# A change to a kernel

A Trainium2 kernel in raw Bass. Each change is traced through the code before it is run; then its result is given, and at the end why.

## The inputs

From the reference program:

~~~python
kernel_name = 'mk_xattn_ffn_d2_seqx_r8_412e62'
~~~

The reference program's inputs, by name, type and shape:

~~~text
x: float32 [8, 128, 256]
ctx_2048: float32 [8, 128, 256]
L0_xattn_encoding: float32 [2, 1, 1, 256, 8]
L0_xattn_Wq: float32 [128, 128]
L0_xattn_bq: float32 [128]
L0_xattn_Wk: float32 [128, 128]
L0_xattn_bk: float32 [128]
L0_xattn_Wv: float32 [128, 128]
L0_xattn_bv: float32 [128]
L0_xattn_Wm: float32 [128, 128]
L0_xattn_bm: float32 [128]
L0_ffn_router_weight: float32 [16, 256]
L0_ffn_e_bias: float32 [16]
L0_ffn_w_up: float32 [16, 256, 128]
L0_ffn_w_down: float32 [16, 128, 256]
L0_ffn_shared_up: float32 [256, 512]
L0_ffn_shared_down: float32 [512, 256]
L1_xattn_Wq: float32 [256, 256]
L1_xattn_Wk: float32 [256, 256]
L1_xattn_Wv: float32 [256, 256]
L1_ffn_W: float32 [256, 256]
L1_ffn_bias: float32 [256]
L1_ffn_rw1: float32 [64, 256]
L1_ffn_rb1: float32 [64]
L1_ffn_rw2: float32 [32, 64]
L1_ffn_rb2: float32 [32]
L1_ffn_A: float32 [16, 16, 256]
L1_ffn_B: float32 [16, 256, 16]
L1_ffn_gates: float32 [16]
~~~

## The kernel

This version passes the check below. Parts that the changes do not touch are left out, as marked.

~~~python
from contextlib import ExitStack
import numpy as np
import concourse.bass as bass
from concourse import mybir
F32 = mybir.dt.float32
BF16 = mybir.dt.bfloat16
I32 = mybir.dt.int32
ALU = mybir.AluOpType
ACT = mybir.ActivationFunctionType
AX_X = mybir.AxisListType.X
P = 128
NB = 8
# ... lines 13 to 24 left out
NE = 16
INTER = 128
SHARED = 512
NCH = NE + SHARED // INTER
# ... lines 29 to 34 left out
TILES = 2 * TOK // P + NE - 1
TILE_PAIRS = (TILES + 1) // 2
# ... lines 37 to 41 left out
        self.eng, self.sem, self.base, self.n = eng, sem, 0, 0
    def then(self, ins):
        self.n += 1
        ins.then_inc(self.sem, 1)
        self.eng.wait_ge(self.sem, self.base + self.n)
# ... lines 47 to 51 left out
def build(nc, t, out):
    with ExitStack() as ctx:
        def sb(name, shape, dt=F32):
            return ctx.enter_context(nc.sbuf_tensor(name, shape, dt))
        def sem(name):
            return ctx.enter_context(nc.semaphore(name))
        psum = ctx.enter_context(nc.psum_tensor("psum", [P, 8, 512], F32))
# ... lines 59 to 104 left out
        before = sb("before", [P, P], BF16)
# ... lines 106 to 115 left out
        weight = sb("weight", [P, 2, NB])
# ... lines 117 to 120 left out
        top = [sb(f"top{i}", [P, NB]) for i in range(2)]
# ... lines 122 to 185 left out
        y_free = sem("y_free")
# ... lines 187 to 198 left out
        owner_ready = sem("owner_ready")
# ... lines 200 to 211 left out
        k_out = [sem(f"k_out{i}") for i in range(NB)]
        k_fill = sem("k_fill")
        t_full = sem("t_full")
        t_done = sem("t_done")
        u_full = sem("u_full")
        w_done = sem("w_done")
        r_done = sem("r_done")
        s_done = sem("s_done")
        d_full = sem("d_full")
        y_out = sem("y_out")
        y_stored = [sem(f"y_stored{i}") for i in range(OUT_DEPTH)]
        gathered = [sem(f"gathered{i}") for i in range(NB)]
        xt_full = sem("xt_full")
        xt_free = sem("xt_free")
        wm_full = sem("wm_full")
        lg_full = sem("lg_full")
        lg_taken = sem("lg_taken")
        hot_ready = sem("hot_ready")
# ... lines 230 to 235 stand in the diff
        experts_added = sem("experts_added")
        dve_step = sem("dve_step")
        pool_step = sem("pool_step")
        def misc(u):
            return psum[:, 4 + (u % 3 if u < A_END else u % 2), :]
        def exp_buf(k):
            return psum[:, 2 * (k % 2):2 * (k % 2) + 2, :]
        def pv_bank(i):
            return psum[:, 6 + i, :]
        def ffn_x(b):
            return (qstk if b < NB // 2 else kstk)[2][:].rearrange("p k n -> p (k n)").bitcast(F32)[
                :, (b % 4) * D:(b % 4 + 1) * D]
        def f32_of(stack):
            return stack[:].rearrange("p k n -> p (k n)").bitcast(F32)
        def tile_x(n):
            k = n % IN_DEPTH
            return prob[k // 2][:, (k % 2) * 2 * D:(k % 2 + 1) * 2 * D]
        def tile_xT(n):
# ... lines 254 to 279 left out
        def owners_on(engine):
            return nc.values_load_multi_w_load_instructions(
                owner_i[0:1, 0:TILES], engines=[engine], min_val=0, max_val=NE - 1, bass_reorder=False,
                skip_runtime_bounds_check_because="counted from zero and clamped to the last expert on chip")[1]
# ... lines 284 to 322 left out
        N_SHARED = NCH - NE
# ... lines 324 to 344 left out
            return first_use(C_FIRST, c_uses, C_STEPS, c_flags, b)
        C_END = c_base(NB)
        D_USES = [("o",), ("dxT", 4), ("dxT", 5), ("dxT", 6), ("dxT", 7), ("dh", 1), ("dlg", 1)]
        def d_index(use):
            return C_END + D_USES.index(use)
        C_KINDS = ([use_[0] for use_ in C_PRO]
                   + [use_[0] for b_ in range(NB) for spot_ in range(2 * C_STEPS) for use_ in c_uses(spot_, *c_flags(b_))]
                   + [use_[0] for use_ in D_USES])
        def until(kinds, u):
            return len([x for x in C_KINDS[0:u - B_END + 1] if x in kinds])
        def wait_freed(eng, u):
            kind = C_KINDS[u - B_END]
            if kind == "v":
                eng.wait_ge(v_copied, until(("v",), u))
            elif kind == "xT":
                eng.wait_ge(x_copied, until(("xT",), u))
            else:
                eng.wait_ge(misc_free, B_END + until(("q", "qT", "o", "dxT", "dh", "dlg"), u))
        def xt_bank(b):
# ... lines 364 to 370 stand in the diff
            return 96 * (b // SETS + 1) + 16 * (b % SETS == 0)
        def ones_of(eng, par):
            halves = vt[par][:].rearrange("m a (g t j) r -> m (a g) t j r", g=2, t=2)
            eng.memset(halves[:, :, 0, :, 24:25], 1.0)
            eng.memset(halves[:, :, 1, :, 17:18], 1.0).then_inc(pv_free, 1)
        def add_factors(eng):
            eng.tensor_tensor(qk[:], rope_ab[:, 0], rope_ab[:, 1], ALU.add).then_inc(qk_ready, 1)
        def take_rest(eng, par):
            eng.tensor_tensor(qk_rest[:], qk[:], parts[par][:, :, 0, :], ALU.subtract).then_inc(rest_done, 1)
        def take_third(eng, par, tens=slice(0, 2)):
            eng.tensor_tensor(parts[par][:, tens, 2, :], qk_rest[:, tens, :], parts[par][:, tens, 1, :], ALU.subtract
                              ).then_inc(lo_done, 1)
        block = ctx.enter_context(nc.Block())
        @block.sync
        def _(sp):
            def by_channel(par, ten, first, n):
                return scr[par, ten].rearrange("(c t) n -> c t n", t=8)[:, first:first + n, :]
            x_rows = t["x"].rearrange("b p d -> p b d")
            sp.dma_start(xall[:, 0:FIRST, :], x_rows[:, 0:FIRST, :]).then_inc(x_in[0], 16)
# ... lines 390 to 397 left out
            def write_queries(src, par, done):
                for part, (first, n) in enumerate(((0, 3), (3, 2), (5, 1))):
                    sp.dma_start(by_channel(par, 0, first, n), src[:, part:part + 1, :].broadcast_to((P, n, D))
# ... lines 401 to 410 left out
            def first_to_dram():
                src = parts[0]
                sp.wait_ge(hi_done, 1)
                sp.dma_start(by_channel(0, 0, 0, 3), src[:, 0, 0:1, :].broadcast_to((P, 3, D))).then_inc(parts_out[0], 16)
                sp.dma_start(by_channel(0, 1, 0, 4)[:, 0:4:3, :], src[:, 1, 0:1, :].broadcast_to((P, 2, D))
# ... lines 416 to 418 left out
                sp.dma_start(by_channel(0, 0, 3, 2), src[:, 0, 1:2, :].broadcast_to((P, 2, D))).then_inc(parts_out[0], 16)
                sp.dma_start(by_channel(0, 1, 1, 4)[:, 0:4:3, :], src[:, 1, 1:2, :].broadcast_to((P, 2, D))
# ... lines 421 to 463 left out
            sp.dma_start(by_key[:, :, TERMS:8, :].rearrange("b c t n -> c b (t n)"),
                         by_channel(0, 1, TERMS, 2).rearrange("c t n -> c (t n)").unsqueeze(1).broadcast_to((P, NB, 2 * D))
# ... lines 466 to 473 left out
            def keys_c_to_dram(b):
                sp.wait_ge(k_lo, b // 2 + 1)
                for first, n in ((0, 3), (3, 2), (5, 1)):
                    sp.dma_start(by_key[b, :, first:first + n, :], k_parts(b // 2)[:, b % 2, 0:n, :]
                                 ).then_inc(k_out[b], 16)
# ... lines 479 to 493 left out
                sp.wait_ge(parts_c[b], 48)
                for half in range(2):
                    sp.dma_start(qstk[b % SETS][:, 4 * half:4 * half + 4, :], stack_rows(b % SETS, 0, half)
                                 ).then_inc(stack_c[b % SETS][half], 16)
            def load_pair(n):
                if n >= IN_DEPTH:
                    sp.wait_ge(t_full, n - IN_DEPTH + 1)
                sp.dma_start(used(tile_x(n), n).rearrange("p (t d) -> p t d", d=D), pair_rows(sorted_x, n)
                             ).then_inc(tile_in[n % IN_DEPTH], 16)
            def store_pair(n):
                sp.wait_ge(y_out, n + 1)
                sp.dma_start(pair_rows(sorted_y, n), used(tile_y(n), n).rearrange("p (t d) -> p t d", d=D)
                             ).then_inc(y_stored[n % OUT_DEPTH], 16)
            sp.wait_ge(st_full, NB * PAIRS)
            sp.wait_ge(k_scaled, CTX_PAIRS)
            sp.wait_ge(scattered, 16 * 2 * NB)
            for n in range(IN_DEPTH):
                load_pair(n)
            for n in range(TILE_PAIRS):
# ... lines 513 to 521 stand in the diff
                sp.wait_ge(k_out[b], 48)
            sp.wait_ge(k_fill, 16)
            sp.wait_ge(gathered[1], 32)
            for b in range(SETS):
                keys_c_from_dram(b)
            for b in range(NB):
                if b >= SETS:
                    keys_c_from_dram(b)
                queries_c_to_dram(b)
                queries_c_from_dram(b)
            for b in range(NB):
                sp.wait_ge(result, b + 1)
                sp.dma_start(out[b], xall[:, b, :]).then_inc(out_done, 16)
            sp.wait_ge(out_done, 16 * NB)
        @block.tensor
        def _(pe):
            def project(b, w, bank):
                src = xn[b % 2][:] if w == 0 else ctx_all[:, b, :]
                for r in range(2):
# ... lines 541 to 660 left out
                    if b == NB - 1 and spot in (12, 14):
                        turn_x(spot // 2 - 6)
            def transposes(blocks, bank):
                for n, blk in enumerate(blocks):
                    last = nc.tensor.transpose(bank[:, n * P:(n + 1) * P], blk, eye[:])
                last.then_inc(misc_full, 1)
            def up(c, g):
                n = c * N_SHARED + g
                if n >= 2:
                    pe.wait_ge(relu_done, n - 1)
                else:
                    pe.wait_ge(k_raw, n + 1)
                pe.wait_ge(xt_free, 4 * c + 4)
                for f in range(2):
                    last = nc.tensor.matmul(psum[:, n % 2, :], wup[:, f, NE + g, :],
                                            xnT[:, f, c * HALF:(c + 1) * HALF], start=(f == 0), stop=(f == 1))
                last.then_inc(h_full, 1)
            def down(c, g):
                n = c * N_SHARED + g
# ... lines 680 to 688 stand in the diff
                                            start=(g == 0 and j % 2 == 0), stop=(g == N_SHARED - 1),
                                            skip_group_check=True)
                if g == N_SHARED - 1:
                    last.then_inc(y_full, 1)
            def logits(b):
                pe.wait_ge(xt_free, b + 1)
                if b == 0:
                    pe.wait_ge(pv_free, NB + 2)
                for f in range(2):
                    last = nc.tensor.matmul(lg_bank[:, b * NE:(b + 1) * NE], xnT[:, f, b * P:(b + 1) * P], wr[:, f, :],
                                            start=(f == 0), stop=(f == 1))
                last.then_inc(lg_full, 1)
            def rank():
                pe.wait_ge(const_ready, 2)
                pe.wait_ge(hot_ready, 1)
                h16 = hot16[:].rearrange("p b e -> p (b e)")
                nc.tensor.matmul(rank_bank[:, 0:P], before[:], h16, start=True, stop=False, skip_group_check=True)
                for s in range(1, NB):
# ... lines 707 to 712 left out
            def turn_context(p):
                if p >= 2:
                    pe.wait_ge(cT_free, p - 1)
                else:
                    pe.wait_ge(xt_free, NB - 1 + p)
                for n in range(4):
                    last = nc.tensor.transpose(psum[:, 4 + p % 2, n * P:(n + 1) * P],
                                               ctx_all[:, 2 * p + n // 2, (n % 2) * P:(n % 2 + 1) * P], eye[:])
                last.then_inc(cT_full, 1)
            def project_keys(p):
                pe.wait_ge(cT_free, p + 1)
                for t_ in range(2):
                    for f in range(2):
                        last = nc.tensor.matmul(psum[:, p, t_ * D:(t_ + 1) * D],
                                                ctx_all[:, 2 * p + t_, f * P:(f + 1) * P], wc[:, f, D:2 * D],
                                                start=(f == 0), stop=(f == 1))
                last.then_inc(k_full, 1)
            def turn_keys(p):
# ... lines 731 to 736 stand in the diff
                last.then_inc(kT_full, 1)
            pe.wait_ge(ffn_in, FFN_IN)
            for b in range(2, NB - 1):
                turn_x(b)
            for b in range(3):
                logits(b)
            pe.wait_ge(o3_ready, NB)
            output(wm_bank).then_inc(wm_full, 1)
            for b in range(3, NB - 1):
                logits(b)
            turn_x(NB - 1)
            logits(NB - 1)
            pe.wait_ge(w2_in, 16 * 6)
            turn_context(0)
            turn_context(1)
            project_keys(0)
            turn_context(2)
            project_keys(1)
# ... lines 755 to 760 left out
            for n in range(2 * N_SHARED):
                down(n // N_SHARED, n % N_SHARED)
                if n + 2 < 2 * N_SHARED:
                    up((n + 2) // N_SHARED, (n + 2) % N_SHARED)
# ... lines 765 to 827 left out
            def turn(n):
                pe.wait_ge(tile_in[n % IN_DEPTH], 16 * times_of(n % IN_DEPTH, n + 1, IN_DEPTH))
                if n >= 2:
                    pe.wait_ge(t_done, n - 1)
                for t_ in range(len(tiles_of(n))):
                    for f in range(2):
                        last = nc.tensor.transpose(psum[:, 6 + n % 2, (2 * t_ + f) * P:(2 * t_ + f + 1) * P],
                                                   tile_x(n)[:, (2 * t_ + f) * P:(2 * t_ + f + 1) * P], eye[:])
                last.then_inc(t_full, 1)
            def tile_up(n):
                pe.wait_ge(t_done, n + 1)
                pe.wait_ge(w_done, n + 1)
                if n >= 2:
                    pe.wait_ge(r_done, n - 1)
                for t_ in range(len(tiles_of(n))):
                    for f in range(2):
                        last = nc.tensor.matmul(psum[:, n % 2, t_ * P:(t_ + 1) * P],
                                                tile_w(n, t_)[:, f * P:(f + 1) * P],
                                                tile_xT(n)[:, (2 * t_ + f) * P:(2 * t_ + f + 1) * P],
                                                start=(f == 0), stop=(f == 1))
                last.then_inc(u_full, 1)
            def tile_down(n, experts):
                pe.wait_ge(s_done, n + 1)
                if n >= 2:
                    pe.wait_ge(y_out, n - 1)
                for t_, tile in enumerate(tiles_of(n)):
                    w = wdn[:, bass.ds(experts[tile], 1), :].rearrange("p o d -> p (o d)")
# ... lines 855 to 874 stand in the diff
                if n >= 2:
                    wait_freed(pe, u - 2)
                c_use(kind, b, b % 2, misc(u), u)
            pe.wait_ge(r_done, TILE_PAIRS)
            pe.wait_ge(y_out, TILE_PAIRS)
            scores_c(0, 0, 0)
            def slot_c(b0, i, shape):
                b = b0 + 2 * i
                o, m, t2, pqk, late = flags = c_flags(shape)
                n = 0
                for spot in range(2 * C_STEPS):
                    step = spot // 2
                    if spot % 2:
                        pv_c(b, b0 % 2, step)
                    elif step < C_STEPS - 1:
                        scores_c(b, b % SETS, step + 1)
                    elif m:
                        scores_c(b + 1, (b + 1) % SETS, 0)
                    for kind, *what in c_uses(spot, *flags):
# ... lines 894 to 915 left out
            def wide(b):
                if b >= 4:
                    pe.wait_ge(result, b - 3)
                for f in range(2):
                    last = nc.tensor.matmul(psum[:, b % 4, :], xnT[:, f, b * P:(b + 1) * P], wd[:, f, :],
                                            start=(f == 0), stop=(f == 1))
                last.then_inc(wide_done, 1)
            def flip_wxa(b):
# ... lines 924 to 926 left out
                for f in range(2):
                    last = nc.tensor.transpose(psum[:, 6 + b % 2, f * P:(f + 1) * P], wxa[b % 4][:, f * P:(f + 1) * P],
                                               eye[:])
                last.then_inc(wt_full, 1)
            def delta(b):
                pe.wait_ge(wt_done, b + 1)
                for f in range(2):
                    last = nc.tensor.matmul(psum[:, b % 4, 0:D], wxaT[b % 2][:, f, :], wb[:, f, :],
# ... lines 935 to 968 left out
        def _(act):
# ... lines 970 to 994 left out
            def zero_rows(first, n):
                act.dma_start(sorted_x[first * P:(first + n) * P, :].rearrange("(t p) d -> p t d", p=P),
                              zero_row[:].unsqueeze(1).broadcast_to((P, n, D))).then_inc(zeros_out, 16)
# ... lines 998 to 1025 left out
            def activate(c, g):
                n = c * N_SHARED + g
                act.wait_ge(h_full, n + 1)
                nc.scalar.activation(rel[n % 2][:], psum[:, n % 2, :], ACT.Relu).then_inc(relu_done, 1)
# ... lines 1030 to 1037 left out
            act.wait_ge(lg_taken, 1)
            nc.scalar.activation(sc[:], sc[:], ACT.Exp, scale=-1.0).then_inc(sig_ready, 1)
            def square_keys(p):
                act.wait_ge(k_full, p + 1)
                nc.scalar.activation(k_squares(p), psum[:, p, :], ACT.Square).then_inc(k_squared, 1)
                nc.scalar.copy(k_flat(p), psum[:, p, :]).then_inc(k_raw, 1)
            def keys_hi(p):
                if p == 2:
                    act.wait_ge(scattered, 16 * 2 * NB)
                act.wait_ge(kT_full, p + 1)
                nc.scalar.copy(k_parts(p)[:, :, 0, :], psum[:, 4 + p % 2, :].rearrange("p (t n) -> p t n", t=2)
                               ).then_inc(k_hi, 1)
            def keys_mid(p):
                act.wait_ge(k_rest, p + 1)
                nc.scalar.copy(k_parts(p)[:, :, 1, :], qk_rest[:]).then_inc(k_mid, 1)
            def take_weights(n):
                if n >= 2:
                    act.wait_ge(u_full, n - 1)
                for t_, tile in enumerate(tiles_of(n)):
                    w = wup[:, :, bass.ds(experts[tile], 1), :].rearrange("p f o i -> p f (o i)")
                    last = nc.scalar.copy(tile_w(n, t_).rearrange("p (f i) -> p f i", f=2), w)
                last.then_inc(w_done, 1)
            for p in range(CTX_PAIRS):
                act.wait_ge(cT_full, p + 1)
                nc.scalar.copy(ctx_all[:, 2 * p:2 * p + 2, :].rearrange("p t n -> p (t n)"), psum[:, 4 + p % 2, :]
                               ).then_inc(cT_free, 1)
                if p >= 1:
                    square_keys(p - 1)
# ... lines 1066 to 1090 stand in the diff
            def first_parts_c(u, bank, par, gone):
                act.wait_ge(misc_full, u + 1)
                if gone is not None:
                    act.wait_ge(parts_c[gone], 48)
                nc.scalar.copy(parts[par][:, 0, 0, :], bank[:, 0:D]).then_inc(hi_done, 1)
            def second_parts_c(u, par):
                wait_freed(act, u)
                nc.scalar.copy(parts[par][:, 0, 1, :], qk_rest[:, 0, :]).then_inc(mid_done, 1)
            def take_values_c(b, u, bank):
                act.wait_ge(misc_full, u + 1)
                if b >= 2:
                    act.wait_ge(pv_done, NB * QUADS + (b - 1) * C_STEPS)
                nc.scalar.copy(vt[b % 2][:].rearrange("m a h r -> m (a h) r")[:, :, 8:16],
                               bank[:, 0:D].rearrange("m (h d) -> m h d", d=HD)).then_inc(v_copied, 1)
            def take_x_c(u, bank):
                act.wait_ge(misc_full, u + 1)
                nc.scalar.copy(xT1[:], bank[:, 0:D].rearrange("p (f n) -> p f n", f=2)).then_inc(x_copied, 1)
            for n, (kind, b) in enumerate(C_PRO):
                u = B_END + n
# ... lines 1110 to 1159 left out
            def take_wxa(b):
# ... lines 1161 to 1163 left out
                nc.scalar.copy(wxaT[b % 2][:], psum[:, 6 + b % 2, 0:D].rearrange("p (f n) -> p f n", f=2)
# ... lines 1165 to 1173 left out
        def _(pool):
# ... lines 1175 to 1199 left out
            def normalize(b):
                nc.gpsimd.tensor_scalar(xn[b % 2][:], xall[:, b, :], nmean[:, b:b + 1], rstd[:, b:b + 1],
                                        ALU.add, ALU.mult).then_inc(xn_ready, 1)
            def divide(b):
# ... lines 1204 to 1209 left out
                for g in range(2):
                    last = nc.gpsimd.tensor_tensor(
                        o[:, g], cells[:, g, :, 0:2 * HD].rearrange("p n (t d) -> p n t d", d=HD),
                        by[:, g].unsqueeze(3).broadcast_to((P, 8, 2, HD)), ALU.mult)
# ... lines 1214 to 1255 left out
            pool.wait_ge(slots_ready, 1)
# ... lines 1257 to 1264 left out
                pool.wait_ge(k_mid, p + 1)
                nc.gpsimd.tensor_tensor(k_parts(p)[:, :, 2, :], qk_rest[:], k_parts(p)[:, :, 1, :], ALU.subtract
                                        ).then_inc(k_lo, 1)
            def third_c(b):
                pool.wait_ge(mid_done, NB + b + 1)
                take_third(nc.gpsimd, b % 2, 0)
            for r in range(OUT_DEPTH):
                pool.wait_ge(y_stored[r], 16 * times_of(r, TILE_PAIRS, OUT_DEPTH))
            for b in range(6):
                gather(b)
            third_c(0)
            for b in (6, 7):
                gather(b)
            def add_experts(b):
                pool.wait_ge(gathered[b], 32)
                for k in range(2):
                    steps.then(nc.gpsimd.tensor_scalar(gather_buf(b, k), gather_buf(b, k), weight[:, k, b:b + 1], 1.0,
                                                       ALU.mult, ALU.mult))
                steps.then(nc.gpsimd.tensor_tensor(gather_buf(b, 0), gather_buf(b, 0), gather_buf(b, 1), ALU.add))
# ... lines 1284 to 1289 stand in the diff
            for b in range(NB - 2, NB):
                third_c(b)
        @block.vector
        def _(dve):
            steps = Steps(dve, dve_step)
            def rsqrt(o, var, scale, eps, n, work=None):
                v, a = work or (rs_v[:, 0:n], rs_a[:, 0:n])
                steps.then(nc.vector.tensor_scalar(v, var, scale * ROOT_GAIN ** 2,
                                                   eps if not isinstance(eps, float) else eps * ROOT_GAIN ** 2,
                                                   ALU.mult, ALU.add))
                steps.then(nc.vector.tensor_scalar(o.bitcast(I32), v.bitcast(I32), -0.5, float(RSQRT_GUESS),
                                                   ALU.mult, ALU.add))
                for gain in (1.0, STEP_GAIN):
                    steps.then(nc.vector.tensor_tensor(a, o, v, ALU.mult))
                    steps.then(nc.vector.tensor_tensor(a, a, o, ALU.mult))
                    steps.then(nc.vector.scalar_tensor_tensor(out=a, in0=a, scalar=-10 / 3 * gain, in1=a,
                                                              op0=ALU.add, op1=ALU.mult))
                    steps.then(nc.vector.scalar_tensor_tensor(out=o, in0=a, scalar=5.0 * gain ** 2, in1=o,
                                                              op0=ALU.add, op1=ALU.mult))
# ... lines 1309 to 1320 left out
            def normalize(b, par):
                nc.vector.tensor_scalar(xn[par][:], xall[:, b, :], mv[:, b, 0:1], rstd[:, b:b + 1] if isinstance(b, int)
                                        else rstd[:, bass.ds(b, 1)], ALU.subtract, ALU.mult).then_inc(xn_ready, 1)
# ... lines 1324 to 1331 left out
            def factors(ten, bank):
                for r in range(2):
                    last = nc.vector.scalar_tensor_tensor(
                        out=rope_ab[:, r, ten, :], in0=bank[:, r * D:(r + 1) * D],
                        scalar=cols[:, 2 * ten + r:2 * ten + r + 1], in1=rope[:, r, :], op0=ALU.add, op1=ALU.mult)
# ... lines 1337 to 1369 left out
            nc.vector.tensor_copy(fill[:, 1, 0], cols[:, 7:8].broadcast_to((P, D))).then_inc(fill_set, 1)
            dve.wait_ge(rope_in, 16)
            steps.then(nc.vector.tensor_scalar(rope[:, 1, :], rope[:, 1, :], cols[:, 6:7], None, ALU.mult))
            for use in PROLOGUE:
# ... lines 1374 to 1385 left out
                else:
# ... lines 1387 to 1400 left out
                    if (kind, b) == ("q", 1):
                        norm_stats(FIRST, NB - FIRST, 4)
                        normalize(2, 0)
                        nc.vector.tensor_scalar(nmean[:], mv[:, :, 0], -1.0, None, ALU.mult).then_inc(stats_ready, 1)
# ... lines 1405 to 1455 left out
            def spread(small, big, n):
                return small.unsqueeze(2).broadcast_to((P, big, n))
            def pick(hot_o, peak, v, groups, n):
                num = rows[:, 3 * NE:3 * NE + n] if n == NE else rows[:, 4 * NE - n:4 * NE]
                num = num.unsqueeze(1).broadcast_to((P, groups, n))
                th = hot_t[:].rearrange("p b e -> p (b e)")[:, 0:groups * n].rearrange("p (b e) -> p b e", e=n)
                low = top_i[:, 0:groups]
                steps.then(nc.vector.tensor_reduce(peak.unsqueeze(2), v, AX_X, ALU.max))
                steps.then(nc.vector.tensor_tensor(th, v, spread(peak, groups, n), ALU.is_equal))
                steps.then(nc.vector.tensor_tensor(th, th, num, ALU.mult))
                steps.then(nc.vector.tensor_reduce(low.unsqueeze(2), th, AX_X, ALU.min))
                steps.then(nc.vector.tensor_tensor(hot_o, num, spread(low, groups, n), ALU.is_equal))
            def drop(v, hot_i):
                steps.then(nc.vector.scalar_tensor_tensor(out=v, in0=hot_i, scalar=-3.0e38, in1=v,
                                                          op0=ALU.mult, op1=ALU.add))
# ... lines 1471 to 1479 left out
            nc.vector.tensor_tensor(sc[:], lg_bank.rearrange("p (b e) -> p b e", e=NE), spread(rstd[:], NB, NE), ALU.mult
                                    ).then_inc(lg_taken, 1)
            nc.vector.tensor_tensor(inv_var[:], rstd[:], rstd[:], ALU.mult)
# ... lines 1483 to 1485 left out
            steps.then(nc.vector.tensor_tensor(sel_s[:], sc[:], rows[:, 0:NE].unsqueeze(1).broadcast_to(
# ... lines 1487 to 1491 left out
            steps.then(nc.vector.tensor_reduce(gsum[:].rearrange("p b g -> p (b g)").unsqueeze(2),
                                               pair_sum[:], AX_X, ALU.max))
            other = gsum[:].unsqueeze(2).broadcast_to((P, NB, 4, 4))
            own = gsum[:].unsqueeze(3).broadcast_to((P, NB, 4, 4))
            before_me = earlier[:].unsqueeze(1).broadcast_to((P, NB, 4, 4))
# ... lines 1497 to 1499 left out
            steps.then(nc.vector.tensor_tensor(beats[:, 1], beats[:, 1], before_me, ALU.mult))
            steps.then(nc.vector.tensor_tensor(beats[:, 0], beats[:, 0], beats[:, 1], ALU.add))
            steps.then(nc.vector.tensor_reduce(gsum[:].rearrange("p b g -> p (b g)").unsqueeze(2),
                                               beats[:, 0].rearrange("p b g j -> p (b g) j"), AX_X, ALU.add))
            steps.then(nc.vector.tensor_scalar(gsum[:], gsum[:], 2.0, None, ALU.is_lt))
            steps.then(nc.vector.tensor_tensor(
                s4, s4, spread(gsum[:].rearrange("p b g -> p (b g)"), NB * 4, 4), ALU.mult))
            pick(hot[0][:], top[0][:], sel_s[:], NB, NE)
            drop(sel_s[:], hot[0][:])
            pick(hot[1][:], top[0][:], sel_s[:], NB, NE)
# ... lines 1510 to 1519 left out
            steps.then(nc.vector.scalar_tensor_tensor(
                out=hot_t[:], in0=page_end[:, 0:NE].unsqueeze(1).broadcast_to((P, NB, NE)), scalar=float(P),
                in1=ahead, op0=ALU.mult, op1=ALU.add))
            steps.then(nc.vector.tensor_tensor(picked[:], hot_all[:], hot_t[:].unsqueeze(1).broadcast_to(per),
                                               ALU.mult))
            steps.then(nc.vector.tensor_reduce(slot_f[:].unsqueeze(2),
                                               picked[:].rearrange("p k b e -> p (k b) e"), AX_X, ALU.add))
            nc.vector.tensor_copy(slots[:], slot_f[:]).then_inc(slots_ready, 1)
            ends = page_end[0:1, 1:NE + 1].unsqueeze(1).broadcast_to((1, TILES, NE))
            lot = lgT[0:1, 0:TILES * NE].rearrange("p (t e) -> p t e", e=NE)
            steps.then(nc.vector.tensor_tensor(lot, page_no[0:1], ends, ALU.is_ge))
            steps.then(nc.vector.tensor_reduce(owner[0:1, 0, :].unsqueeze(2), lot, AX_X, ALU.add))
            nc.vector.tensor_scalar(owner_i[0:1, :], owner[0:1, 0, :], float(NE - 1), None, ALU.min
                                    ).then_inc(owner_ready, 1)
            dve.wait_ge(slots_ready, 1)
            def expert_weights():
                per = [P, 2, NB, NE]
                steps.then(nc.vector.tensor_tensor(picked[:], hot_all[:], sc[:].unsqueeze(1).broadcast_to(per),
                                                   ALU.mult))
                steps.then(nc.vector.tensor_reduce(weight[:].rearrange("p k b -> p (k b)").unsqueeze(2),
                                                   picked[:].rearrange("p k b e -> p (k b) e"), AX_X, ALU.add))
                steps.then(nc.vector.tensor_tensor(top[0][:], weight[:, 0], weight[:, 1], ALU.add))
# ... lines 1542 to 1559 stand in the diff
            def take_tile_y(n):
                dve.wait_ge(d_full, n + 1)
                if n >= OUT_DEPTH:
                    dve.wait_ge(y_stored[n % OUT_DEPTH], 16 * times_of(n % OUT_DEPTH, n, OUT_DEPTH))
                nc.vector.tensor_copy(used(tile_y(n), n), used(psum[:, 2 + n % 2, :], n)).then_inc(y_out, 1)
            def add_experts(first, n):
                for b in range(first, first + n):
                    dve.wait_ge(gathered[b], 32)
                for k in range(2):
                    for b in range(first, first + n):
                        last = nc.vector.scalar_tensor_tensor(
                            out=xall[:, b, :], in0=gather_buf(b, k), scalar=weight[:, k, b:b + 1], in1=xall[:, b, :],
                            op0=ALU.mult, op1=ALU.add)
                    steps.then(last)
            def attend_norm(first, n):
                if first < 4:
                    add_experts(first, n)
                else:
                    dve.wait_ge(experts_added, first - 3)
# ... lines 1579 to 1582 left out
                if first > 3:
                    nc.vector.tensor_scalar(nmean[:, first:first + 1], mv[:, first:first + 1, 0], -1.0, None, ALU.mult
                                            ).then_inc(mean_ready, 1)
                steps.then(nc.vector.tensor_scalar(eps_v[:, first:first + n], mv[:, first:first + n, 1],
                                                   RMS_EPS * ROOT_GAIN ** 2, RMS_EPS * LN_EPS * ROOT_GAIN ** 2,
                                                   ALU.mult, ALU.add))
# ... lines 1589 to 1593 left out
            def reduce_keys(p):
                dve.wait_ge(k_squared, p + 1)
                return nc.vector.tensor_reduce(rope_ab[:, 0, 1, 64 * p:64 * p + 64].unsqueeze(2), heads(k_squares(p)),
                                               AX_X, ALU.add)
            def scale_keys(p):
                dve.wait_ge(k_raw, p + 1)
                nc.vector.tensor_tensor(heads(k_flat(p)), heads(k_flat(p)), rope_ab[:, 0, 0, 64 * p:64 * p + 64
                                        ].unsqueeze(2).broadcast_to((P, 64, HD)), ALU.mult).then_inc(k_scaled, 1)
            def rest_keys(p):
                dve.wait_ge(k_hi, p + 1)
                if p:
                    dve.wait_ge(k_lo, p)
                nc.vector.tensor_tensor(qk_rest[:], psum[:, 4 + p % 2, :].rearrange("p (t n) -> p t n", t=2),
                                        k_parts(p)[:, :, 0, :], ALU.subtract).then_inc(k_rest, 1)
            def c_use(kind, par, bank, b):
                if kind == "q":
                    dve.wait_ge(sq_done, b + 1)
                    steps.then(nc.vector.tensor_reduce(ss[:, 0:32].unsqueeze(2), heads(sq[:, 0:D]), AX_X, ALU.add))
                    rsqrt(rs[:, 0:32], ss[:, 0:32], 1.0 / HD, eps_v[:, b:b + 1], 32)
                    nc.vector.tensor_tensor(heads(qkn[:, 0]), heads(bank[:, 0:D]),
                                            rs[:, 0:32].unsqueeze(2).broadcast_to((P, 32, HD)), ALU.mult
# ... lines 1615 to 1624 left out
            def divide_c(b, i):
                dve.wait_ge(pv_done, NB * QUADS + b * C_STEPS + 2 * (i + 1))
                nc.vector.transpose(pvT[:], pv_bank(i)).then_inc(pv_free, 1)
                dve.wait_ge(pv_free, NB + 2 * b + i + 3)
                cells = pvT[:].rearrange("p (x r) -> p x r", r=32)
                steps.then(nc.vector.reciprocal(den[:, 0:16], cells[:, :, HD]))
                steps.then(nc.vector.tensor_tensor(
                    o2[:, i * P:(i + 1) * P].rearrange("p (n g d) -> p g n d", n=4, d=HD),
                    cells[:, :, 0:HD].rearrange("p (g n) d -> p g n d", g=4),
                    den[:, 0:16].rearrange("p (g n) -> p g n", g=4).unsqueeze(3).broadcast_to((P, 4, 4, HD)), ALU.mult))
                if i == 1:
                    nc.vector.transpose(o3[:], o2[:]).then_inc(o3_ready, 1)
            def c_pro(use):
                n = C_PRO.index(use)
                dve.wait_ge(misc_full, B_END + n + 1)
                c_use(use[0], use[1] % 2, misc(B_END + n), use[1])
            for p in range(CTX_PAIRS - 1):
                reduce_keys(p)
            steps.then(reduce_keys(CTX_PAIRS - 1))
# ... lines 1644 to 1661 stand in the diff
            center(1, 1)
            c_pro(("q", 0))
            c_pro(("qT", 0))
            attend_norm(2, 1)
            dve.wait_ge(x_copied, 1)
            center(2, 0)
            c_pro(("q", 1))
            c_pro(("qT", 1))
            attend_norm(3, 1)
            dve.wait_ge(x_copied, 2)
            center(3, 1)
            c_pro(("q", 2))
            c_pro(("qT", 2))
            attend_norm(4, 1)
            c_pro(("q", 3))
            def d_use(kind, n, bank):
                if kind == "dxT":
                    nc.vector.tensor_copy(xnT[:, :, n * P:(n + 1) * P],
                                          bank[:, 0:D].rearrange("p (f n) -> p f n", f=2)).then_inc(misc_free, 1)
                    if n % 4 < 2:
                        normalize(n + 2, n % 2)
                elif kind == "dh":
# ... lines 1684 to 1687 left out
                    nc.vector.tensor_tensor(eh[:], eh[:], zh[:], ALU.mult).then_inc(misc_free, 1)
                else:
                    lg = sel_s[:, 0:4, :]
                    h0, h1 = hot[0][:, 0:4, :], hot[1][:, 0:4, :]
                    for q in range(2):
                        row = rows[:, (q + 1) * NE:(q + 2) * NE].unsqueeze(1).broadcast_to((P, 4, NE))
                        src = bank[:, 0:4 * NE].rearrange("p (b e) -> p b e", e=NE) if q == 0 else lg
                        steps.then(nc.vector.tensor_tensor(lg, src, row, ALU.add))
                    pick(h0, top[0][:, 0:4], lg, 4, NE)
                    drop(lg, h0)
                    pick(h1, top[1][:, 0:4], lg, 4, NE)
                    nc.vector.tensor_tensor(top_i[:, 0:4], top[1][:, 0:4], top[0][:, 0:4], ALU.subtract
# ... lines 1700 to 1704 left out
            def weights_of(c):
                h0, h1 = hot[0][:, 0:4, :], hot[1][:, 0:4, :]
                dve.wait_ge(egap_done, c + 1)
                steps.then(nc.vector.tensor_scalar(top[0][:, 0:4], top_i[:, 0:4], 1.0, None, ALU.add))
                steps.then(nc.vector.reciprocal(top[0][:, 0:4], top[0][:, 0:4]))
                steps.then(nc.vector.tensor_tensor(top[1][:, 0:4], top_i[:, 0:4], top[0][:, 0:4], ALU.mult))
                steps.then(nc.vector.tensor_tensor(h0, h0, spread(top[0][:, 0:4], 4, NE), ALU.mult))
                steps.then(nc.vector.tensor_tensor(h1, h1, spread(top[1][:, 0:4], 4, NE), ALU.mult))
# ... lines 1713 to 1753 left out
            def weigh(b):
# ... lines 1755 to 1757 left out
                nc.vector.tensor_tensor(wxa[b % 4][:].rearrange("p (e r) -> p e r", e=NE),
                                        psum[:, b % 4, D:2 * D].rearrange("p (e r) -> p e r", e=NE),
                                        spread(comb[:, b, :], NE, D // NE), ALU.mult).then_inc(wxa_done, 1)
            def add_bias(b):
                steps.then(nc.vector.tensor_tensor(xall[:, b, :], xall[:, b, :], rows[:, 4 * NE:4 * NE + D], ALU.add))
            def finish(b):
                dve.wait_ge(delta_done, b + 1)
                nc.vector.tensor_tensor(xall[:, b, :], psum[:, b % 4, 0:D], xall[:, b, :], ALU.add
# ... lines 1766 to 1793 left out
def layouts(inp):
# ... lines 1795 to 1834 left out
    t = {"wr": blocks(a["L0_ffn_router_weight"].T), "rows": np.broadcast_to(row, (P, row.size)),
# ... lines 1836 to 1851 left out
~~~

## The check

Each version is built for the chip and then run in the instruction-level simulator with its race detector on. The run must end, and the outputs must be finite and agree with the reference within bounds. A version can fail by a data race, a semaphore race, a deadlock, NaN or inf, wrong values, a read of memory that it has not written, or a refusal by the build. The simulator fills memory that was never written with NaN and refuses most reads of bytes that still belong to an earlier tile.

## Change 1, to the kernel above

~~~diff
--- before.py
+++ after.py
@@ -230,6 +230,7 @@
         rank_full = sem("rank_full")
         k_raw = sem("k_raw")
         slots_ready = sem("slots_ready")
+        weights_ready = sem("weights_ready")
         v_copied = sem("v_copied")
         x_copied = sem("x_copied")
         mean_ready = sem("mean_ready")
@@ -364,7 +365,7 @@
             return psum[:, 4 + b % 2, :]
         wm_bank, lg_bank, rank_bank = psum[:, 6, 0:D], psum[:, 7, 0:NB * NE], psum[:, 6, 0:P + NE]
         def y_banks(y):
-            return psum[:, 2:4, :] if y % 2 == 0 else psum[:, 6:8, :]
+            return psum[:, 2:4, :] if y % 2 == 0 else psum[:, 4:6, :]
         def stack_rows(par, ten, half):
             return scr[par, ten].rearrange("(k r) n -> r k n", r=P)[:, 4 * half:4 * half + 4, :]
         def parts_count(b):
@@ -513,9 +514,9 @@
                 if n + IN_DEPTH < TILE_PAIRS:
                     load_pair(n + IN_DEPTH)
                 store_pair(n)
-                if n in (3, 7, 11, 14):
+                if n in (5, 9, 12, 15):
                     for b in range(2):
-                        keys_c_to_dram(2 * ((n + 1) // 4 - 1 + n // 14) + b)
+                        keys_c_to_dram(2 * ((n - 5) // 3) + b)
             for r in range(OUT_DEPTH):
                 sp.wait_ge(y_stored[r], 16 * times_of(r, TILE_PAIRS, OUT_DEPTH))
             for b in range(NB):
@@ -680,9 +681,6 @@
                 pe.wait_ge(a_done, n + 1)
                 if n == 0:
                     pe.wait_ge(k_raw, CTX_PAIRS)
-                if n == N_SHARED:
-                    pe.wait_ge(lg_taken, 1)
-                    pe.wait_ge(slots_ready, 1)
                 for j in range(4):
                     last = nc.tensor.matmul(y_banks(c)[:, j // 2, (j % 2) * D:(j % 2 + 1) * D],
                                             act2[n % 2][:, j * P:(j + 1) * P], wdn[:, NE + g, :],
@@ -731,6 +729,8 @@
                 pe.wait_ge(k_scaled, p + 1)
                 if p >= 2:
                     pe.wait_ge(k_rest, p - 1)
+                else:
+                    pe.wait_ge(y_free, 2)
                 for n in range(4):
                     last = nc.tensor.transpose(psum[:, 4 + p % 2, n * P:(n + 1) * P], k_flat(p)[:, n * P:(n + 1) * P],
                                                eye[:])
@@ -855,20 +855,22 @@
                     last = nc.tensor.matmul(psum[:, 2 + n % 2, t_ * D:(t_ + 1) * D],
                                             act2[n % 2][:, t_ * P:(t_ + 1) * P], w, start=True, stop=True)
                 last.then_inc(d_full, 1)
+            pe.wait_ge(lg_taken, 1)
+            pe.wait_ge(slots_ready, 1)
+            turn(0)
+            turn(1)
             pe.wait_ge(owner_ready, 1)
             experts = owners_on(mybir.EngineType.PE)
-            turn_keys(0)
-            turn_keys(1)
-            pe.wait_ge(y_free, 2)
-            for n in range(-2, TILE_PAIRS):
+            tile_up(0)
+            pe.wait_ge(y_free, 1)
+            for n in range(TILE_PAIRS):
                 if n + 2 < TILE_PAIRS:
                     turn(n + 2)
-                if 0 <= n + 1 < TILE_PAIRS:
+                if n + 1 < TILE_PAIRS:
                     tile_up(n + 1)
-                if n >= 0:
-                    tile_down(n, experts)
-                if n in (4, 7):
-                    turn_keys(2 + n // 7)
+                tile_down(n, experts)
+                if n in (1, 2, 5, 8):
+                    turn_keys({1: 0, 2: 1, 5: 2, 8: 3}[n])
             pe.wait_ge(k_rest, CTX_PAIRS)
             for n, (kind, b) in enumerate(C_PRO):
                 u = B_END + n
@@ -1066,25 +1068,23 @@
             square_keys(CTX_PAIRS - 1)
             for n in range(2 * N_SHARED):
                 activate(n // N_SHARED, n % N_SHARED)
-            act.wait_ge(owner_ready, 1)
-            experts = owners_on(mybir.EngineType.Activation)
-            take_weights(0)
-            keys_hi(0)
+                if n == 2:
+                    act.wait_ge(owner_ready, 1)
+                    experts = owners_on(mybir.EngineType.Activation)
+                if n in (4, 5):
+                    take_weights(n - 4)
             for n in range(TILE_PAIRS):
-                if n + 1 < TILE_PAIRS:
+                if 2 <= n + 1 < TILE_PAIRS:
                     take_weights(n + 1)
                 wide = len(tiles_of(n)) * P
                 act.wait_ge(u_full, n + 1)
                 nc.scalar.activation(rel[n % 2][:, 0:wide], psum[:, n % 2, 0:wide], ACT.Relu).then_inc(r_done, 1)
                 act.wait_ge(r_done, n + 1)
                 nc.scalar.activation(act2[n % 2][:, 0:wide], rel[n % 2][:, 0:wide], ACT.Square).then_inc(s_done, 1)
-                if n == 0:
-                    keys_mid(0)
-                    keys_hi(1)
-                if n in (3, 7, 10):
-                    keys_mid((n + 1) // 4 + n // 10)
-                if n in (5, 8):
-                    keys_hi(2 + n // 8)
+                if n in (5, 8, 10, 13):
+                    keys_mid({5: 0, 8: 1, 10: 2, 13: 3}[n])
+                if n in (3, 4, 7, 11):
+                    keys_hi({3: 0, 4: 1, 7: 2, 11: 3}[n])
             def squares(b, u, bank):
                 act.wait_ge(misc_full, u + 1)
                 nc.scalar.activation(sq[:, 0:D], bank[:, 0:D], ACT.Square).then_inc(sq_done, 1)
@@ -1284,6 +1284,7 @@
                 nc.gpsimd.tensor_tensor(xall[:, b, :], gather_buf(b, 0), xall[:, b, :], ALU.add
                                         ).then_inc(experts_added, 1)
             third_c(1)
+            pool.wait_ge(weights_ready, 1)
             for b in range(4, NB):
                 add_experts(b)
                 third_c(b - 2)
@@ -1542,18 +1543,20 @@
                 steps.then(nc.vector.tensor_scalar(top[0][:], top[0][:], 1e-20, None, ALU.add))
                 steps.then(nc.vector.reciprocal(top[1][:], top[0][:]))
                 steps.then(nc.vector.tensor_tensor(top[1][:], top[1][:], inv_var[:], ALU.mult))
-                steps.then(nc.vector.tensor_tensor(weight[:], weight[:], top[1][:].unsqueeze(1).broadcast_to((P, 2, NB)),
-                                                   ALU.mult))
+                nc.vector.tensor_tensor(weight[:], weight[:], top[1][:].unsqueeze(1).broadcast_to((P, 2, NB)),
+                                        ALU.mult).then_inc(weights_ready, 1)
+                dve.wait_ge(weights_ready, 1)
             dve.wait_ge(w2_in, 16 * 6)
             steps.then(nc.vector.tensor_scalar(nrb1[:, 1:2], nrb1[:, 0:1], -1.0, None, ALU.mult))
-            def add_shared(c):
+            def add_shared(c, first=0, n=4):
                 dve.wait_ge(y_full, c + 1)
-                for j in range(4):
+                for j in range(first, first + n):
                     b = 4 * c + j
                     last = nc.vector.scalar_tensor_tensor(
                         out=xall[:, b, :], in0=y_banks(c)[:, j // 2, (j % 2) * D:(j % 2 + 1) * D],
                         scalar=inv_var[:, b:b + 1], in1=xall[:, b, :], op0=ALU.mult, op1=ALU.add)
-                last.then_inc(y_free, 1)
+                if first + n == 4:
+                    last.then_inc(y_free, 1)
             def take_turned(n):
                 dve.wait_ge(t_full, n + 1)
                 nc.vector.tensor_copy(used(tile_xT(n), n), used(psum[:, 6 + n % 2, :], n)).then_inc(t_done, 1)
@@ -1644,18 +1647,18 @@
             rsqrt(rope_ab[:, 0, 0, :], rope_ab[:, 0, 1, :], 1.0 / HD, RMS_EPS, D, (qk[:, 0, :], qk[:, 1, :]))
             for p in range(CTX_PAIRS):
                 scale_keys(p)
-            for c in range(2):
-                add_shared(c)
-            dve.wait_ge(y_free, 2)
-            expert_weights()
-            rest_keys(0)
+            add_shared(0)
             for n in range(TILE_PAIRS + 2):
                 if n < TILE_PAIRS:
                     take_turned(n)
+                if n in (1, 2):
+                    add_shared(1, 2 * n - 2, 2)
                 if n >= 2:
                     take_tile_y(n - 2)
-                if n in (4, 8, 11):
-                    rest_keys(n // 4 + n // 11)
+                if n in (5, 8, 10, 13):
+                    rest_keys({5: 0, 8: 1, 10: 2, 13: 3}[n])
+            dve.wait_ge(y_free, 2)
+            expert_weights()
             attend_norm(0, 1)
             center(0, 0)
             attend_norm(1, 1)
~~~

### Trace

1. Hunks in order.
   - A semaphore `weights_ready` is added.
   - `y_banks(1)` moves from PSUM banks 6,7 to 4,5.
   - SP stores key pairs at n = 5, 9, 12, 15.
   - `down` loses its `lg_taken`/`slots_ready` waits.
   - `turn_keys(0/1)` gain `y_free` 2.
   - PE hoists `turn(0)`, `turn(1)`, `tile_up(0)` and moves the key turns to n = 1, 2, 5, 8.
   - ACT reads `experts` after activate 2, takes weights 0 and 1 after activates 4 and 5, and moves `keys_hi`/`keys_mid`.
   - Pool waits on `weights_ready`.
   - `expert_weights` ends in that increment. `add_shared` is split.
   - DVE runs `add_shared(1)` in halves at n = 1, 2, `rest_keys` at 5, 8, 10, 13, and `expert_weights` last.

2. Constants: 31 tiles, 16 pairs, N_SHARED = 4, four context pairs.

3. Are banks 4,5 free when `down(1,0)` writes them? `turn_context(2)` and `turn_context(3)` last wrote them, and ACT copied them out with `cT_free`. PE waits `cT_free` 4 in `project_keys(3)`, and the copies precede the `k_raw` 4 that `down` needs at n == 0. The flags hold: j = 0 starts and clears the bank, j = 1 lands on clear bits and overwrites, and later g accumulate. This is the PSUM rule of the Trainium skill's page "PSUM — Partial Sum Buffer". Banks are free.

4. The waits removed from `down` guarded `lg_bank` (7) and `rank_bank` (6). The next writers there are `turn(0)` (bank 6) and `turn(1)` (bank 7). `pe.wait_ge(lg_taken, 1)` and `pe.wait_ge(slots_ready, 1)` now stand directly before them. Moved, not lost.

5. Next writer of banks 4,5: `turn_keys(0)` and `turn_keys(1)`, both behind `y_free` 2. Increments: `add_shared(0)` gives 1. `add_shared(1,0,2)` has first + n = 2, none. `add_shared(1,2,2)` has 4, giving 2. The halves cover j = 0,1 then 2,3, and DVE's in-order queue puts the first before the second. Banks 2,3: `tile_down(0)` comes after `pe.wait_ge(y_free, 1)`, which means half 0 was read.

6. Does `tile_up(0)` overwrite bank 0 while ACT still reads `up(6)`? `w_done` 1 now follows only activate 4, so it no longer proves that. But PE already passed `a_done` 8 in `down(7)`. The a_done producer is in left-out code, but it makes `act2` for h number 7 from `rel[1]`, so `relu_done` 8 precedes it. Bank 1 is covered equally. `rel` and `act2` reuse on ACT follows `u_full` 1, and matmuls complete in program order, so `down(6)` and `down(7)` have read `act2`.

7. Could ACT's early `owner_ready` wait deadlock? After activate 2 ACT blocks until DVE computes owners, which needs `rank()` on PE. If `rank()` came after `down(3)`, which needs activate 3, this would be a cycle. The call is not printed. Lines 755 to 760 are six lines between `project_keys(1)` and the loop, and `turn_context(3)`, two `project_keys`, two `up` and `rank()` would fill them. It is known that it preceded the old wait in `down(4)`. A likely close, not a certain one.

8. First trips. PE: turn 0, turn 1, `tile_up(0)` (t_done 1, w_done 1). DVE: add_shared(0), n = 0 take 0, n = 1 take 1 then half of c = 1 (`y_full` 2, already issued). PE n = 0: turn(2) needs t_done 1, tile_up(1) needs t_done 2 and w_done 2, tile_down(0) needs s_done 1. ACT n = 0 skips the weight take since 1 < 2; n = 1 takes 2 behind u_full 1. PE n = 1: turn(3), tile_up(2) with t_done 3, tile_down(1), then turn_keys(0) behind y_free 2, given at DVE n = 2 after take 2. No cycle.

9. Keys, pair 0: turned at PE n = 1, hi at ACT n = 3, rest at DVE n = 5. ACT n = 3 needs tile_up(3), issued at PE n = 2. `keys_mid(0)` at ACT n = 5 waits k_rest 1; DVE at n = 5 first needs take 5 and y 3, both from PE n = 3. Pair 2: PE n = 5 waits k_rest 1, given at DVE n = 5. ACT hi 2 is at n = 7. Rest 1 at DVE n = 8 needs k_hi 2 (ACT 4) and k_lo 1 (after mid 0, ACT 5). PE n = 8 turns key pair 3 behind k_rest 2; DVE n = 8 needs turn(8) and tile_down(6), both from PE n = 6. Rest 2 at n = 10 needs k_hi 3 and k_lo 2. Rest 3 at n = 13 needs ACT n = 11 and mid 2 (ACT 10). ACT n = 13 then waits k_rest 4, and tile_up(13) needs t_done 14 from the start of DVE n = 13. All advance.

10. SP indices: n = 5 gives 0,1; 9 gives 4//3 = 1, so 2,3; 12 gives 7//3 = 2, so 4,5; 15 gives 10//3 = 3, so 6,7. All eight batches appear once. At n = 5 SP has already issued its load and waits k_lo 1, which needs only ACT and DVE at trip 5. At n = 15 it waits k_lo 4, from ACT n = 13. No cycle with `y_stored`.

11. `qk_rest`: each rest after the first waits `k_lo` p, and mid p waits `k_rest` p + 1, so writer and readers alternate. The C prologue on PE waits `k_rest` 4 before reusing banks 4,5.

12. `weight` has readers on DVE, after `dve.wait_ge(weights_ready, 1)`, and on Pool, after its own wait. One increment, no clear: no semaphore race. Pool's wait comes after third_c(0) and third_c(1); do these need DVE work that waits on Pool? DVE reaches `experts_added` only at `attend_norm(4, 1)`, past expert_weights and past the query parts those calls need. No cycle.

13. Does anything overwrite `picked`, `hot_all`, `sc` or `inv_var` before the late `expert_weights`? The printed tile-phase writes into SBUF touch tile buffers, `rel`, `act2`, `k_parts`, `qk_rest` and `xall`. Gathers may overlap it. The placement of `tile_xT`, `tile_y`, `tile_w`, `k_parts` and `gather_buf` is left out.

14. `take_weights(0)` now runs while `up` calls for c = 1 may still read `xnT`. If `tile_w` lay in that storage it would race, but its definition is in lines 254 to 279. `tile_xT(0)` is safer: t_full 1 follows `down(7)`.

15. Weighing: each printed bank and count closes. Residual risk is in unseen aliases and the place of `rank()`. The riskiest visible access is `turn_keys(0)` into bank 4, closed by `pe.wait_ge(y_free, 2)`. The forecast is a pass, with a race through an early `tile_w` as the leading alternative.

Verdict before the run: it passes the check (chance of passing: 77 in 100).

### Result

The version passed the check. It also gave the right result on a Trainium2 chip.

## Why change 1 passed

A near version deadlocked:

~~~text
DeadlockException: Deadlock detected!
simulate(): machine quiescent with 24 timeline(s) still parked — deadlock:
  core 0 I-1961: parked on SemWait { wait: SyncWait { sync_type: semaphore, id: 191, ant_name: Some("k_rest"), wait_mode: sem_ge_imm, wait_value: Some(1), wait_reg: None }, receive_overhead_ns: 29 }
  core 0 I-254: parked on SemWait { wait: SyncWait { sync_type: semaphore, id: 210, ant_name: Some("y_out"), wait_mode: sem_ge_imm, wait_value: Some(4), wait_reg: None }, receive_overhead_ns: 0 }
[cut]
~~~

From that version to this one:

~~~diff
--- before.py
+++ after.py
@@ -871,5 +871,5 @@
                 tile_down(n, experts)
                 if n in (1, 2, 5, 8):
-                    turn_keys((n + 1) // 3 + n // 2 % 2)
+                    turn_keys({1: 0, 2: 1, 5: 2, 8: 3}[n])
             pe.wait_ge(k_rest, CTX_PAIRS)
             for n, (kind, b) in enumerate(C_PRO):
~~~

The easiest break is the order of the key turns on PE. `turn_keys(p)` with p >= 2 runs `pe.wait_ge(k_rest, p - 1)`, and the first `k_rest` comes from `rest_keys(0)` at DVE trip 5, behind `take_turned(5)`. That needs `t_full` 6, from `turn(5)` at PE trip 3. So `turn_keys(2)` may not come before that turn. The line `turn_keys({1: 0, 2: 1, 5: 2, 8: 3}[n])` puts it at PE trip 5; pairs 0 and 1 wait only for `k_scaled` and `y_free`.

The near version used `(n + 1) // 3 + n // 2 % 2`. For n = 1, 2, 5, 8 this gives 0, 2, 2, 3. At trip 2 PE therefore asks for `k_rest` 1 before issuing `turn(5)`, and DVE cannot reach the increment. The message shows I-1961 parked on `k_rest` 1, likely PE's wait, since ACT's first `k_rest` wait is at its trip 5. I-254, parked on `y_out` 4, is likely SP in `store_pair(3)`: `tile_down(3)` was never issued, and `y_out` stops at 3. The rule comes from the code's own counts, and the message confirms it.

The trace in hindsight. The forecast was right. Step 9 decided it: "PE n = 5 waits k_rest 1, given at DVE n = 5", with the turns DVE needs issued at PE trip 3. One step is false. Step 10 says `k_lo` 1 "needs only ACT and DVE at trip 5"; the increment is Pool's, after `pool.wait_ge(k_mid, p + 1)`, so Pool is needed too, besides the PE work that the ACT and DVE trips wait for. The conclusion stands.

Step 7 rested on a guess about left-out lines; the pass shows no cycle through `rank()`. Steps 6, 13 and 14 also leaned on unprinted lines: the `a_done` producer, the buffers behind `picked`, and `tile_w`. The race detector reported nothing on them, and the chip gave the right result.

To carry over. When work on one engine is moved to other trips of a pipelined loop, evaluate its index expression at each listed trip, then check that the semaphore value it waits for needs nothing that the same engine issues later.
